# A change to a kernel

A Trainium2 kernel in raw Bass. Each change is traced through the code before it is run; then its result is given, and at the end why.

## The inputs

The reference program's inputs, by name, type and shape:

~~~text
x: float32 [12500, 128]
src: int32 [200000]
dst: int32 [200000]
edge_attr_4: float32 [200000, 4]
edge_weight: float32 [200000]
node_vec1: float32 [12500, 1]
L0_gnn_sc_ws: float32 [32, 32]
L0_gnn_sc_wv: float32 [32, 32]
L0_gnn_lin1_ws: float32 [32, 32]
L0_gnn_lin1_wv: float32 [32, 32]
L0_gnn_fc_w1: float32 [8, 64]
L0_gnn_fc_w2: float32 [64, 64]
L0_gnn_fc_w3: float32 [64, 128]
L0_gnn_lin2_ws: float32 [64, 32]
L0_gnn_lin2_wv: float32 [64, 32]
L0_gnn_alpha_w: float32 [64, 1]
~~~

## The kernel

This version passes the check below. Parts that the changes do not touch are left out, as marked.

~~~python
from contextlib import ExitStack
import numpy as np
import concourse.bass as bass
from concourse import mybir
F32 = mybir.dt.float32
I32 = mybir.dt.int32
ALU = mybir.AluOpType
ACT = mybir.ActivationFunctionType
AX_X = mybir.AxisListType.X
P = 128
NODES, DIM = 12500, 128
EDGES = 200000
MUL, RBF, HID = 32, 8, 64
CUTOFF = 6.0
EPS = 1e-5
TILES = 6
GROUP = TILES * P
SLOTS = 4
QUAD = SLOTS * GROUP
ITERS = EDGES // QUAD
assert EDGES - ITERS * QUAD <= GROUP
HALF = QUAD // 2
SEGS = 16
SEG = QUAD // SEGS
UNIT = 2 * SEG
UNITS = HALF // UNIT
EDGES_PAD = (ITERS + 2) * QUAD
DCOLS = EDGES_PAD // P
GROUPS = (ITERS + 1) * SLOTS
OFFSET = [(u % 2) * HALF + (u // 2) * GROUP for u in range(SLOTS)]
NO_NODE = 1 << 20
NBLK = -(-NODES // P)
NB = 4
STEPS = NBLK // NB
REST = NBLK - STEPS * NB
REST_ROWS = [min(P, NODES - (STEPS * NB + j) * P) for j in range(REST)]
MSG = 8 * MUL
COLS = MSG + 1
TINY = 2e-5
FAR = 65536.0
ROUND = 1.5 * 2 ** 23
TURN = float(np.nextafter(np.float32(2 * np.pi), np.float32(0)))
# ... lines 43 to 45 left out
def gnn_kernel(nc, x, src, dst, sh, dist, node_vec, sc_ws, sc_wv, lin1_ws, lin1_wv,
               fc_w1, fc_w2, fc_w3, lin2_ws, lin2_wv, alpha_w, out):
    lin_table = nc.dram_tensor("lin_table", [NODES, DIM], F32, kind="Internal").ap()
    sc_table = nc.dram_tensor("sc_table", [NODES, DIM], F32, kind="Internal").ap()
    a_table = nc.dram_tensor("a_table", [EDGES_PAD], F32, kind="Internal").ap()
    q_table = nc.dram_tensor("q_table", [EDGES_PAD], F32, kind="Internal").ap()
    key_table = nc.dram_tensor("key_table", [GROUPS * GROUP], F32, kind="Internal").ap()
# ... lines 53 to 55 left out
        lo = (STEPS * NB + j) * P
        return table[lo:lo + REST_ROWS[j], :]
    def group_blocks():
        return [(b, min(P, GROUPS - b * P)) for b in range(-(-GROUPS // P))]
    GB = len(group_blocks())
    def edges(i, u):
        return bass.ds(i * QUAD + OFFSET[u], GROUP)
    with ExitStack() as top:
        def sb(name, shape, dt=F32, ctx=top):
            return ctx.enter_context(nc.sbuf_tensor(name, shape, dt))
        agg = sb("agg", [P, (NBLK + 1) * COLS])
        ident = sb("ident", [P, P])
# ... lines 68 to 78 left out
        win_lo = sb("win_lo", [P, GB])
# ... lines 80 to 86 left out
        with ExitStack() as st:
            def s1(name, shape, dt=F32):
                return sb(name, shape, dt, st)
            def sem(name):
                return st.enter_context(nc.semaphore(name))
            XB, OB = 6, 3
            xq = s1("xq", [P, XB, NB, DIM])
            bn = s1("bn", [P, XB, NB, 6])
            mean_var = s1("mean_var", [P, XB, NB, 2])
            eps = s1("eps", [P, 1])
            std = s1("std", [P, XB, NB])
            rstd = s1("rstd", [P, XB, NB])
            shift = s1("shift", [P, XB, NB])
# ... lines 100 to 131 left out
            psT = st.enter_context(nc.psum_tensor("psT", [P, 2, NB * P], F32))
            psN = st.enter_context(nc.psum_tensor("psN", [P, 2, NB, 2 * DIM], F32))
            psW = st.enter_context(nc.psum_tensor("psW", [P, 512], F32))
            psA = st.enter_context(nc.psum_tensor("psA", [P, 512], F32))
# ... lines 136 to 139 left out
            w_nodes_in, w_edges_in, a_out, q_out, wv_landed, first_src = sem("w_nodes_in"), sem("w_edges_in"), sem("a_out"), sem("q_out"), sem("wv_landed"), sem("first_src")
            zeroed, shaped, iotas, ones_set = sem("zeroed"), sem("shaped"), sem("iotas"), sem("ones_set")
# ... lines 142 to 144 left out
            attr_turned, attr_ready = sem("attr_turned"), sem("attr_ready")
            const_step, win_step, spread, span_row = sem("const_step"), sem("win_step"), sem("spread"), sem("span_row")
            abs_ready, dist_step, cos_ready = sem("abs_ready"), sem("dist_step"), sem("cos_ready")
            agg_zero, diag_ready, w_sc_in, w_sc_done, eps_set, dst_real = (
                sem("agg_zero"), sem("diag_ready"), sem("w_sc_in"), sem("w_sc_done"), sem("eps_set"), sem("dst_real"))
            UNROLL = XB
            LOOPS = (STEPS - UNROLL) // UNROLL
            PEELED = LOOPS * UNROLL
            with nc.Block() as block:
                @block.sync
                def _(sp):
                    def load_x(t, j):
# ... lines 157 to 167 left out
                    for b, n in group_blocks():
                        sp.dma_start(dst_i[0:n, b, :], dst[b * P * GROUP:(b * P + n) * GROUP].rearrange("(g e) -> g e", e=GROUP)).then_inc(dst_in[b], 16)
                    sp.wait_ge(zeroed, 1)
                    sp.dma_start(attr_raw[0:NBLK - 1, :], node_vec[0:(NBLK - 1) * P, :].rearrange("(b p) o -> b (p o)", p=P)).then_inc(attr_in, 16)
                    sp.dma_start(attr_raw[NBLK - 1:NBLK, 0:NODES - (NBLK - 1) * P],
                                 node_vec[(NBLK - 1) * P:, :].rearrange("(b p) o -> b (p o)", b=1)).then_inc(attr_in, 16)
                    sp.dma_start(d_in[:], dist.rearrange("(p c) -> p c", p=P)).then_inc(dist_in, 16)
                    for j in range(XB):
                        load_x(0, j)
                    for half in range(2):
                        rows = slice(half * HID, (half + 1) * HID)
                        sp.dma_start(wv_in[rows, :], lin2_wv).then_inc(wv_landed, 16)
                    sp.wait_ge(dist_step, 1)
                    sp.dma_start(a_table.rearrange("(p c) -> p c", p=P), a_all[:]).then_inc(a_out, 16)
                    sp.wait_ge(zeroed, 7)
                    for s in range(SEGS):
                        half, q = s // (SEGS // 2), s % (SEGS // 2)
# ... lines 185 to 222 left out
                def _(pool):
                    pool.memset(attr_raw[:], 0.0).then_inc(zeroed, 1)
                    pool.memset(w_nodes[:], 0.0).then_inc(zeroed, 1)
                    pool.memset(w_sc[:], 0.0).then_inc(zeroed, 1)
                    pool.memset(ident[:], 0.0).then_inc(zeroed, 1)
                    pool.memset(w1[:], 0.0).then_inc(zeroed, 1)
                    pool.memset(w2[:], 0.0).then_inc(zeroed, 1)
                    pool.memset(w_lin2[:], 0.0).then_inc(zeroed, 1)
                    pool.memset(eps[:], EPS).then_inc(eps_set, 1)
                    pool.memset(ones[:], 1.0).then_inc(ones_set, 1)
                    pool.memset(sel_one[:], 1.0).then_inc(ones_set, 1)
                    pool.memset(least[:], 0.0).then_inc(ones_set, 1)
                    pool.memset(span[:], 0.0).then_inc(ones_set, 1)
                    pool.wait_ge(zeroed, 4)
                    pool.affine_select(out=ident[:], in_=ident[:], compare_op=ALU.not_equal, fill=1.0, base=0,
                                       pattern=[[-1, P]], channel_multiplier=1).then_inc(shaped, 1)
                    pool.iota(iota_i[:], pattern=[[1, P]], base=1, channel_multiplier=0).then_inc(iotas, 1)
                    pool.iota(part_i[:], pattern=[[0, 1]], base=0, channel_multiplier=1).then_inc(iotas, 1)
                    pool.iota(freq_i[:], pattern=[[0, SEGS], [1, RBF]], base=1, channel_multiplier=0).then_inc(iotas, 1)
                    pool.wait_ge(ones_set, 2)
                    pool.affine_select(out=sel_one[:], in_=sel_one[:], compare_op=ALU.is_ge, fill=0.0, base=0,
                                       pattern=[[1, P]], channel_multiplier=-RBF).then_inc(shaped, 1)
                    pool.wait_ge(shaped, 2)
                    pool.affine_select(out=sel_one[:], in_=sel_one[:], compare_op=ALU.is_ge, fill=0.0, base=RBF - 1,
                                       pattern=[[-1, P]], channel_multiplier=RBF).then_inc(shaped, 1)
                    pool.memset(agg[:], 0.0).then_inc(agg_zero, 1)
                    def normalize(t, j, blocks=NB):
                        n, b = t * UNROLL + j, j % 2
                        pool.wait_ge(shift_ready, n + 1)
                        at_least(pool, transposed, n - 1)
                        pool.nop(nofuse=True)
                        for k in range(blocks):
                            last = pool.tensor_scalar(h[:, b, k, :], xq[:, j % XB, k, :], rstd[:, j % XB, k:k + 1], shift[:, j % XB, k:k + 1],
                                                      ALU.mult, ALU.add)
                        last.then_inc(h_ready, 1)
                    for j in range(UNROLL):
                        normalize(0, j)
                        if j == 1:
                            pool.wait_ge(dist_step, 2)
                            pool.tensor_scalar(d_abs[:], turns[:], 1.0, ROUND, ALU.mult, ALU.add).then_inc(dist_step, 1)
                        if j == 2:
                            pool.wait_ge(dist_step, 3)
                            pool.tensor_scalar(d_abs[:], d_abs[:], 1.0, -ROUND, ALU.mult, ALU.add).then_inc(dist_step, 1)
                        if j == 3:
                            pool.wait_ge(dist_step, 4)
                            pool.tensor_tensor(turns[:], d_abs[:], turns[:], ALU.subtract).then_inc(dist_step, 1)
                    with pool.Fori(1, LOOPS) as t:
                        for j in range(UNROLL):
                            normalize(t, j)
                    for n in range(PEELED, STEPS + 1):
                        normalize(n // UNROLL, n % UNROLL, NB if n < STEPS else REST)
                        if n == PEELED:
                            pool.wait_ge(cos_ready, 1)
                            pool.tensor_scalar(turns[:], turns[:], 0.5, 0.5, ALU.mult, ALU.add).then_inc(dist_step, 1)
                    pool.wait_ge(dist_step, 8)
                    pool.dma_start(q_table.rearrange("(p c) -> p c", p=P), turns[:]).then_inc(q_out, 16)
                @block.scalar
                def _(act):
                    def sqrt(t, j):
                        n, b = t * UNROLL + j, j % XB
                        act.wait_ge(aggr_done, n * NB + NB)
                        at_least(act, rstd_ready, n - XB + 1)
                        act.activation(std[:, b, :], mean_var[:, b, :, 1], ACT.Sqrt, bias=eps[:, 0:1]).then_inc(std_ready, 1)
                    def copy_hT(t, j, blocks=NB):
                        n, b = t * UNROLL + j, j % 2
# ... lines 288 to 299 left out
                    def step(t, j):
                        n = t * UNROLL + j
                        ahead = not isinstance(n, int)
                        if ahead or n + 3 <= STEPS:
                            sqrt(t, j + 3)
                        if ahead or n + 1 <= STEPS:
                            copy_hT(t, j + 1, NB if ahead or n + 1 < STEPS else REST)
                        evacuate(t, j, NB if ahead or n < STEPS else REST)
                    for b, n in group_blocks():
                        act.wait_ge(dst_in[b], 16)
                        act.activation(dst_f[0:n, b, :], dst_i[0:n, b, :], ACT.Copy).then_inc(dst_real, 1)
                    act.wait_ge(dist_in, 16)
                    act.activation(d_abs[:], d_in[:], ACT.Abs).then_inc(abs_ready, 1)
                    act.wait_ge(zeroed, 3)
                    for w, ws, wv, landed in ((w_nodes, lin1_ws, lin1_wv, w_nodes_in), (w_sc, sc_ws, sc_wv, w_sc_in)):
                        act.dma_start(w[0:MUL, 0:MUL], ws).then_inc(landed, 16)
                        for m in range(3):
                            lo = (m + 1) * MUL
                            act.dma_start(w[MUL + m:DIM:3, lo:lo + MUL], wv).then_inc(landed, 16)
                    act.wait_ge(eps_set, 1)
                    sqrt(0, 0)
                    sqrt(0, 1)
                    sqrt(0, 2)
                    copy_hT(0, 0)
                    act.wait_ge(attr_ready, 2)
                    for j in range(UNROLL):
                        step(0, j)
                    act.wait_ge(dist_step, 5)
                    act.activation(turns[:], turns[:], ACT.Sin, scale=-TURN).then_inc(cos_ready, 1)
                    with act.Fori(1, LOOPS) as t:
                        for j in range(UNROLL):
                            step(t, j)
# ... lines 332 to 334 left out
                def _(pe):
                    def turn(t, j, blocks=NB):
                        n, b = t * UNROLL + j, j % 2
                        pe.wait_ge(h_ready, n + 1)
                        at_least(pe, hT_ready, n - 1)
                        for k in range(blocks):
                            last = pe.transpose(psT[:, b, k * P:(k + 1) * P], h[:, b, k, :], ident[:])
                        last.then_inc(transposed, 1)
                    def product(t, j, blocks=NB):
                        n, b = t * UNROLL + j, j % 2
                        pe.wait_ge(hT_ready, n + 1)
                        at_least(pe, evacuated, n - 1)
                        for k in range(blocks):
                            last = pe.matmul(psN[:, b, k, :], hT[:, b, k * P:(k + 1) * P], w_nodes[:], start=True, stop=True)
                        last.then_inc(nodes_done, 1)
                    pe.wait_ge(shaped, 1)
                    pe.wait_ge(attr_in, 32)
                    pe.transpose(psA[:, 0:NBLK], attr_raw[:], ident[0:NBLK, 0:NBLK]).then_inc(attr_turned, 1)
                    pe.wait_ge(ones_set, 1)
                    pe.wait_ge(diag_ready, GB)
                    for b, n in group_blocks():
                        last = pe.matmul(psW[:, b * P:b * P + n], ones[0:n, :], base_diag[0:n, b, 0:n], start=True, stop=True)
                    last.then_inc(spread, 1)
                    pe.wait_ge(win_step, 7 * GB + 1)
                    pe.wait_ge(attr_ready, 2)
                    pe.matmul(psA[0:1, 0:P], widest[:], ident[:], start=True, stop=True).then_inc(span_row, 1)
                    turn(0, 0)
                    pe.wait_ge(w_nodes_in, 16 * 4)
                    pe.wait_ge(w_sc_done, 2)
                    for j in range(UNROLL):
                        turn(0, j + 1)
                        product(0, j)
                    with pe.Fori(1, LOOPS) as t:
                        for j in range(UNROLL):
                            turn(t, j + 1)
                            product(t, j)
                    for n in range(PEELED, STEPS + 1):
                        if n < STEPS:
                            turn(n // UNROLL, n % UNROLL + 1, NB if n + 1 < STEPS else REST)
                        product(n // UNROLL, n % UNROLL, NB if n < STEPS else REST)
                @block.vector
                def _(dve):
# ... lines 377 to 389 left out
                    def stats(t, j, blocks=NB):
                        n, b = t * UNROLL + j, j % XB
                        landed = 16 * (t + j // XB + 1)
                        dve.wait_ge(x_in[j % XB], landed if blocks == NB else landed - 16 + 16 * REST)
                        for k in range(NB):
                            dve.bn_stats(bn[:, b, k, :], xq[:, j % XB, k, :]).then_inc(bn_done, 1)
                        dve.wait_ge(bn_done, n * NB + NB)
                        dve.nop(nofuse=True)
                        for k in range(NB):
                            dve.bn_aggr(mean_var[:, b, k, :], bn[:, b, k, :]).then_inc(aggr_done, 1)
                    def scales(t, j):
                        n, b = t * UNROLL + j, j % XB
                        dve.wait_ge(std_ready, n + 1)
                        at_least(dve, h_ready, n - XB + 1)
                        dve.reciprocal(rstd[:, b, :], std[:, b, :]).then_inc(rstd_ready, 1)
                        dve.wait_ge(rstd_ready, n + 1)
                        dve.scalar_tensor_tensor(out=shift[:, b, :], in0=mean_var[:, b, :, 0], scalar=-1.0, in1=rstd[:, b, :],
                                                 op0=ALU.mult, op1=ALU.mult).then_inc(shift_ready, 1)
                    def step(t, j):
                        n = t * UNROLL + j
                        ahead = not isinstance(n, int)
                        if ahead or n + 1 <= STEPS:
                            scales(t, j + 1)
                        if ahead or n + 4 <= STEPS:
                            stats(t, j + 4, NB if ahead or n + 4 < STEPS else REST)
                    win = 0
                    dve.wait_ge(ones_set, 4)
                    for b, n in group_blocks():
                        dve.wait_ge(dst_real, b + 1)
                        dve.tensor_scalar(dst_i[0:n, b, :], dst_i[0:n, b, :], P - 1, None, ALU.bitwise_and).then_inc(win_step, 1)
                        dve.tensor_reduce(least[0:n, b:b + 1], dst_f[0:n, b, :], AX_X, ALU.min).then_inc(win_step, 1)
                        dve.scalar_tensor_tensor(out=row1[0:n, b, :], in0=dst_f[0:n, b, :], scalar=float(NODES), in1=dst_f[0:n, b, :],
                                                 op0=ALU.is_lt, op1=ALU.mult).then_inc(win_step, 1)
                        dve.wait_ge(win_step, win + 3)
                        dve.tensor_reduce(most[0:n, b:b + 1], row1[0:n, b, :], AX_X, ALU.max).then_inc(win_step, 1)
                        dve.wait_ge(win_step, win + 4)
                        dve.tensor_scalar(row1[0:n, b, :], dst_i[0:n, b, :], 1.0, None, ALU.add).then_inc(win_step, 1)
                        dve.tensor_scalar(least[0:n, b:b + 1], least[0:n, b:b + 1], float(NODES - 1), None, ALU.min).then_inc(win_step, 1)
                        dve.wait_ge(win_step, win + 6)
                        dve.tensor_tensor(span[0:n, b:b + 1], most[0:n, b:b + 1], least[0:n, b:b + 1], ALU.subtract).then_inc(win_step, 1)
                        dve.tensor_scalar(base_diag[0:n, b, :], ident[0:n, :], least[0:n, b:b + 1], None, ALU.mult).then_inc(diag_ready, 1)
                        win += 7
                    dve.wait_ge(win_step, win)
                    dve.tensor_reduce(widest[:], span[:], AX_X, ALU.max).then_inc(win_step, 1)
                    dve.tensor_scalar(win_lo[:], least[:], float(-P), None, ALU.add).then_inc(win_step, 1)
                    dve.wait_ge(attr_turned, 1)
                    dve.tensor_scalar(attr_lin[:], psA[:, 0:NBLK], float(MUL ** -0.5), None, ALU.mult).then_inc(attr_ready, 1)
                    dve.tensor_scalar(attr_lin2[:], psA[:, 0:NBLK], float((2 * MUL) ** -0.5), None, ALU.mult).then_inc(attr_ready, 1)
                    dve.wait_ge(abs_ready, 1)
                    dve.tensor_scalar(a_all[:], d_abs[:], TINY, FAR, ALU.max, ALU.min).then_inc(dist_step, 1)
                    dve.wait_ge(dist_step, 1)
                    dve.tensor_scalar(turns[:], a_all[:], 1.0 / (2 * CUTOFF), 0.25, ALU.mult, ALU.add).then_inc(dist_step, 1)
                    stats(0, 0)
                    stats(0, 1)
                    stats(0, 2)
                    scales(0, 0)
                    def by_m(t):
                        return t.rearrange("p (c m) -> p m c", m=3)
                    dve.wait_ge(w_sc_in, 16 * 4)
                    dve.tensor_copy(w_nodes[:, DIM:DIM + MUL], w_sc[:, 0:MUL]).then_inc(w_sc_done, 1)
                    dve.tensor_copy(by_m(w_nodes[:, DIM + MUL:]), w_sc[:, MUL:].rearrange("p (m c) -> p m c", m=3)).then_inc(w_sc_done, 1)
                    dve.wait_ge(wv_landed, 16 * 2)
                    for c, half, m in ((0, 1, 0), (1, 0, 1), (1, 1, 2)):
                        rows = slice(half * HID, (half + 1) * HID)
                        dve.tensor_copy(by_m(w_lin2[rows, c, MUL:DIM])[:, m, :], wv_in[rows, :]).then_inc(w_sc_done, 1)
                    stats(0, 3)
                    def reciprocal(part, parts=4):
                        cols = slice(part * DCOLS // parts, (part + 1) * DCOLS // parts)
                        dve.reciprocal(a_all[:, cols], a_all[:, cols]).then_inc(recip_ready, 1)
                    def places():
                        dve.wait_ge(spread, 1)
                        dve.tensor_copy(base_i[:], psW[:, 0:GROUPS]).then_inc(win_step, 1)
                        dve.wait_ge(win_step, win + 3)
                        dve.tensor_scalar(off_i[:], base_i[:], P - 1, None, ALU.bitwise_and).then_inc(win_step, 1)
                        dve.tensor_scalar(blk0_i[:], base_i[0:1, :], 7, None, ALU.logical_shift_right).then_inc(win_step, 1)
                        dve.wait_ge(win_step, win + 4)
                        dve.tensor_copy(at_hi[:], off_i[:]).then_inc(win_step, 1)
                        dve.wait_ge(win_step, win + 6)
                        dve.tensor_scalar(at_lo[:], at_hi[:], part_f[:, 0:1], None, ALU.is_le).then_inc(win_step, 1)
                        dve.tensor_scalar(at_hi[:], at_hi[:], part_f[:, 0:1], None, ALU.is_gt).then_inc(win_step, 1)
                        dve.tensor_scalar(blk_f[:], blk0_i[:], -1.0, None, ALU.add).then_inc(win_step, 1)
                        dve.wait_ge(span_row, 1)
                        dve.tensor_reduce(span_max[:], psA[0:1, 0:P], AX_X, ALU.max).then_inc(win_step, 1)
                        dve.wait_ge(win_step, win + 10)
                        dve.tensor_copy(span_i[:], span_max[:]).then_inc(win_step, 1)
                        dve.wait_ge(win_step, win + 11)
                        dve.tensor_scalar(more_i[:], span_i[:], 7, None, ALU.logical_shift_right).then_inc(win_step, 1)
                        dve.wait_ge(win_step, win + 12)
                        dve.tensor_scalar(passes_i[:], more_i[:], 1.0, None, ALU.add).then_inc(win_step, 1)
                    for j in range(UNROLL):
                        step(0, j)
                        if j == 0:
                            dve.wait_ge(a_out, 16)
                            reciprocal(0)
                        if j == 3:
                            reciprocal(1)
                    with dve.Fori(1, LOOPS) as t:
                        for j in range(UNROLL):
                            step(t, j)
                    for n in range(PEELED, STEPS + 1):
                        step(n // UNROLL, n % UNROLL)
                        if n == PEELED:
                            reciprocal(2)
                        if n == PEELED + 1:
                            places()
                        if n == PEELED + 2:
                            reciprocal(3)
                        if n == PEELED + 4:
                            dve.wait_ge(dist_step, 6)
                            dve.scalar_tensor_tensor(out=turns[:], in0=d_in[:], scalar=CUTOFF, in1=turns[:],
                                                     op0=ALU.is_le, op1=ALU.mult).then_inc(dist_step, 1)
                            dve.wait_ge(dist_step, 7)
                            dve.wait_ge(recip_ready, 4)
                            dve.tensor_tensor(turns[:], turns[:], a_all[:], ALU.mult).then_inc(dist_step, 1)
                    dve.wait_ge(w_edges_in, 16 * (SEGS + 6))
                    dve.wait_ge(const_step, 7)
                    dve.tensor_scalar(w1[:], w1[:], row_scale[:, 0:1], float(CUTOFF / np.pi), ALU.mult, ALU.mult).then_inc(const_step, 1)
                    dve.tensor_scalar(w3[:], w3[:], float(HID ** -0.5), None, ALU.mult).then_inc(const_step, 1)
        passes = nc.values_load(passes_i[0:1, 0:1], min_val=1, max_val=NBLK)
        with ExitStack() as st:
# ... lines 510 to 512 left out
            def sem(name):
                sems.append(st.enter_context(nc.semaphore(name)))
                return sems[-1]
# ... lines 516 to 533 left out
            ps_rbf = st.enter_context(nc.psum_tensor("ps_rbf", [P, 2, 256], F32))
            ps_h1 = st.enter_context(nc.psum_tensor("ps_h1", [P, 2, 512], F32))
            ps_h2 = st.enter_context(nc.psum_tensor("ps_h2", [P, 2, 512], F32))
            ps_w = st.enter_context(nc.psum_tensor("ps_w", [P, 8 * P], F32))
            ps_agg = st.enter_context(nc.psum_tensor("ps_agg", [P, 512], F32))
# ... lines 539 to 572 left out
                    def _(sp):
                        def load_src(i, u):
                            sp.dma_start(src_ix[:, u, :], src[edges(i, u)].rearrange("(p j) -> p j", j=TILES)).then_inc(src_in[u], 16)
                        def load_harm(i, u):
                            sp.dma_start(harm[:, u], sh[edges(i, u), :].rearrange("(p j) m -> p j m", j=TILES)).then_inc(harm_in[u], 16)
                        def load_key(i, u):
                            sp.dma_start(key[:, u, :], key_table[edges(i, u)].rearrange("(p j) -> p j", j=TILES)).then_inc(key_in[u], 16)
                        def load_aq(i):
                            for k, table in enumerate((a_table, q_table)):
                                sp.dma_start(aq[:, k, :], table[bass.ds(i * QUAD, QUAD)].rearrange("(s c) -> s c", s=SEGS)).then_inc(aq_in, 16)
                        load_aq(0)
                        for u in range(SLOTS):
                            load_harm(0, u)
                        for b, n in group_blocks():
                            sp.wait_ge(key_step, 3 + 2 * (b + 1))
                            sp.dma_start(key_table[b * P * GROUP:(b * P + n) * GROUP].rearrange("(g e) -> g e", e=GROUP),
                                         key_all[0:n, b, :]).then_inc(key_out, 16)
                        sp.wait_ge(key_out, 16 * GB)
                        for u in range(SLOTS):
                            load_key(0, u)
                        sp.wait_ge(rbf_spread, 1)
                        load_aq(1)
                        with sp.Fori(0, ITERS) as i:
                            for u in range(SLOTS):
                                sp.wait_ge(gathered[u], 16 * TILES * (i + 1))
                                load_src(i + 1, u)
                                if u == 1:
                                    sp.wait_ge(rbf_spread, i + 2)
                                    load_aq(i + 2)
                                sp.wait_ge(msg_ready, i * SLOTS + u + 1)
                                load_key(i + 1, u)
                                load_harm(i + 1, u)
                        sp.wait_ge(gathered[0], 16 * TILES * (ITERS + 1))
                        for u in range(SLOTS):
                            sp.wait_ge(src_in[u], 16 * ITERS)
                            load_src(0, u)
                        sp.wait_ge(aq_in, 32 * (ITERS + 2))
                        for u in range(SLOTS):
                            sp.wait_ge(src_in[u], 16 * (ITERS + 1))
                            sp.wait_ge(key_in[u], 16 * (ITERS + 1))
                            sp.wait_ge(harm_in[u], 16 * (ITERS + 1))
                    @block.gpsimd
                    def _(pool):
                        def gather(i, u, first=False):
                            if not first:
                                pool.wait_ge(src_in[u], 16 * i)
                                pool.wait_ge(w_s_ready, i * SLOTS + u - SLOTS + 1)
                                pool.nop(nofuse=True)
                            for j in range(TILES):
                                pool.indirect_dma_start(
                                    lin_g[:, u, j, :], None, lin_table,
                                    bass.IndirectOffsetOnAxis(ap=src_ix[:, u, j:j + 1], axis=0)).then_inc(gathered[u], 16)
                        for u in range(SLOTS):
                            gather(0, u, first=True)
                        with pool.Fori(1, ITERS) as i:
                            for u in range(SLOTS):
                                gather(i, u)
                        gather(ITERS, 0)
# ... lines 631 to 838 left out
        with ExitStack() as st:
            def s3(name, shape, dt=F32):
                return sb(name, shape, dt, st)
            def sem(name):
                return st.enter_context(nc.semaphore(name))
            IN = 4
# ... lines 845 to 856 left out
            ps_aT = st.enter_context(nc.psum_tensor("ps_aT", [P, 2, 2, NB * P], F32))
            ps_l2 = st.enter_context(nc.psum_tensor("ps_l2", [P, 2, NB, 256], F32))
# ... lines 859 to 864 left out
            PRE = IN
            LOOPS = (STEPS - 3 - PRE) // IN
            AFTER = PRE + IN * LOOPS
# ... lines 868 to 888 left out
                def _(sp):
                    def load(n, i):
                        if blocks_of(n) == NB:
                            sp.dma_start(x3[:, i], node_rows(x, n)).then_inc(in3[i], 16)
                            sp.dma_start(sc3[:, i], node_rows(sc_table, n)).then_inc(in3[i], 16)
                        else:
                            for r in range(REST):
                                sp.dma_start(x3[0:REST_ROWS[r], i, r], rest_rows(x, r)).then_inc(in3[i], 16)
                                sp.dma_start(sc3[0:REST_ROWS[r], i, r], rest_rows(sc_table, r)).then_inc(in3[i], 16)
                    def body(n, i):
                        b = i % 2
                        sp.wait_ge(new_ready, n + 1)
                        if blocks_of(n) == NB:
                            sp.dma_start(node_rows(out, n), new[:, b]).then_inc(out3[b], 16)
                        else:
                            for r in range(REST):
                                sp.dma_start(rest_rows(out, r), new[0:REST_ROWS[r], b, r]).then_inc(out3[b], 16)
                        if within(n + IN):
                            load(n + IN, i)
                    for i in range(IN):
                        load(i, i)
                    steps(sp, body)
                    for b in range(2):
                        whole = len(range(b, STEPS, 2))
                        sp.wait_ge(out3[b], 16 * (whole + (REST if b == STEPS % 2 else 0)))
                @block.vector
                def _(dve):
                    def update(n, i):
                        if not within(n):
                            return
                        k, b = blocks_of(n), i % 2
                        dve.wait_ge(alpha_ready, n + 1)
                        dve.tensor_tensor(gain[:, b, 0:k], alpha[:, b, 0:k], scale[:, bass.ds(n * NB, k)], ALU.mult).then_inc(gain_ready, 1)
                        dve.wait_ge(in3[i], loads(n, i))
                        at_least(dve, new_ready, n - 1)
                        dve.wait_ge(gain_ready, n + 1)
                        for j in range(k):
                            last = dve.scalar_tensor_tensor(out=layer[:, b, j, :], in0=ps_l2[:, b, j, 0:DIM], scalar=gain[:, b, j:j + 1],
                                                            in1=sc3[:, i, j, :], op0=ALU.mult, op1=ALU.add)
                        last.then_inc(layer_ready, 1)
                    def copy_low(n, b):
                        if not within(n):
                            return
                        k = blocks_of(n)
                        dve.wait_ge(aT_done, n + 1)
                        at_least(dve, l2_done, n - 1)
                        dve.tensor_copy(aggT[:, b, 0, 0:k * P], ps_aT[:, b, 0, 0:k * P]).then_inc(aT_lo, 1)
                    def body(n, i):
                        k, b = blocks_of(n), i % 2
                        copy_low(n + 1, 1 - b)
                        update(n - 1, (i - 1) % IN)
                        dve.wait_ge(l2_done, n + 1)
                        at_least(dve, alpha_ready, n - 1)
                        dve.tensor_tensor(pre[:, b, 0:k], ps_l2[:, b, 0:k, DIM], scale[:, bass.ds(n * NB, k)], ALU.mult).then_inc(pre_ready, 1)
                    counts = agg[:, 0:NBLK * COLS].rearrange("p (b c) -> p b c", c=COLS)[:, :, MSG]
                    dve.tensor_scalar(count[:], counts, 1.0, None, ALU.max).then_inc(count_ready, 1)
                    dve.wait_ge(count_ready, 1)
                    dve.reciprocal(inv[:], count[:]).then_inc(inv_ready, 1)
                    dve.wait_ge(inv_ready, 1)
                    dve.tensor_tensor(scale[:], inv[:], attr_lin2[:], ALU.mult).then_inc(scale_ready, 1)
                    dve.wait_ge(scale_ready, 1)
                    copy_low(0, 0)
                    steps(dve, body)
                    update(STEPS, STEPS % IN)
                @block.scalar
                def _(act):
                    def copy_sums(n, b):
                        if not within(n):
                            return
                        k = blocks_of(n)
                        at_least(act, aT_done, n - 1)
                        act.activation(sums[:, b, 0:k, :], agg_step(n)[:, :, 0:MSG], ACT.Copy).then_inc(sums_copied, 1)
                    def copy_high(n, b):
                        if not within(n):
                            return
                        k = blocks_of(n)
                        act.wait_ge(aT_done, n + 1)
                        at_least(act, l2_done, n - 1)
                        act.activation(aggT[:, b, 1, 0:k * P], ps_aT[:, b, 1, 0:k * P], ACT.Copy).then_inc(aT_hi, 1)
                    def body(n, i):
                        k, b = blocks_of(n), i % 2
                        copy_high(n + 1, 1 - b)
                        copy_sums(n + 3, 1 - b)
                        act.wait_ge(pre_ready, n + 1)
                        at_least(act, gain_ready, n - 1)
                        act.activation(alpha[:, b, 0:k], pre[:, b, 0:k], ACT.Tanh).then_inc(alpha_ready, 1)
                    copy_sums(0, 0)
                    copy_sums(1, 1)
                    copy_high(0, 0)
                    copy_sums(2, 0)
                    steps(act, body)
                @block.tensor
                def _(pe):
                    def turn(n, b):
                        if not within(n):
                            return
                        pe.wait_ge(sums_copied, n + 1)
                        at_least(pe, aT_lo, n - 1)
                        at_least(pe, aT_hi, n - 1)
                        for j in range(blocks_of(n)):
                            for c in range(2):
                                last = pe.transpose(ps_aT[:, b, c, j * P:(j + 1) * P], sums[:, b, j, c * P:(c + 1) * P], ident[:])
                        last.then_inc(aT_done, 1)
                    def body(n, i):
                        b = i % 2
                        pe.wait_ge(aT_lo, n + 1)
                        pe.wait_ge(aT_hi, n + 1)
                        at_least(pe, layer_ready, n - 1)
                        for j in range(blocks_of(n)):
                            cols = slice(j * P, (j + 1) * P)
                            for c in range(2):
                                last = pe.matmul(ps_l2[:, b, j, 0:DIM + 1], aggT[:, b, c, cols], w_lin2[:, c, :], start=(c == 0), stop=(c == 1))
                        last.then_inc(l2_done, 1)
                        turn(n + 2, b)
                    turn(0, 0)
                    turn(1, 1)
                    steps(pe, body)
                @block.gpsimd
                def _(pool):
                    def body(n, i):
                        k, b = blocks_of(n), i % 2
                        pool.wait_ge(layer_ready, n + 1)
                        at_least(pool, out3[b], n // 2 * 16 if isinstance(n, int) else (n - b) * 8)
                        pool.tensor_tensor(new[:, b, 0:k], layer[:, b, 0:k], x3[:, i, 0:k], ALU.add).then_inc(new_ready, 1)
                    steps(pool, body)
def kernel(x, src, dst, edge_attr_4, edge_weight, node_vec1, L0_gnn_sc_ws, L0_gnn_sc_wv, L0_gnn_lin1_ws, L0_gnn_lin1_wv,
# ... lines 1015 to 1029 left out
    for name, a in inputs.items():
        arrays[f"in_{name}"] = np.ascontiguousarray(a)
        args.append(nc.dram_tensor(f"in_{name}", arrays[f"in_{name}"].shape, mybir.dt.from_np(arrays[f"in_{name}"].dtype),
                                   kind="ExternalInput").ap())
    args.append(nc.dram_tensor("out_dram", (NODES, DIM), F32, kind="ExternalOutput").ap())
# ... lines 1035 to 1037 left out
~~~

## The check

Each version is built for the chip and then run in the instruction-level simulator with its race detector on. The run must end, and the outputs must be finite and agree with the reference within bounds. A version can fail by a data race, a semaphore race, a deadlock, NaN or inf, wrong values, a read of memory that it has not written, or a refusal by the build. The simulator fills memory that was never written with NaN and refuses most reads of bytes that still belong to an earlier tile.

## Change 1, to the kernel above

~~~diff
--- before.py
+++ after.py
@@ -93,6 +93,7 @@
             xq = s1("xq", [P, XB, NB, DIM])
             bn = s1("bn", [P, XB, NB, 6])
             mean_var = s1("mean_var", [P, XB, NB, 2])
+            zero = s1("zero", [P, 1])
             eps = s1("eps", [P, 1])
             std = s1("std", [P, XB, NB])
             rstd = s1("rstd", [P, XB, NB])
@@ -145,11 +146,16 @@
             attr_turned, attr_ready = sem("attr_turned"), sem("attr_ready")
             const_step, win_step, spread, span_row = sem("const_step"), sem("win_step"), sem("spread"), sem("span_row")
             abs_ready, dist_step, cos_ready = sem("abs_ready"), sem("dist_step"), sem("cos_ready")
-            agg_zero, diag_ready, w_sc_in, w_sc_done, eps_set, dst_real = (
-                sem("agg_zero"), sem("diag_ready"), sem("w_sc_in"), sem("w_sc_done"), sem("eps_set"), sem("dst_real"))
+            agg_zero, diag_ready, w_sc_in, w_sc_done, zero_set, dst_real = (
+                sem("agg_zero"), sem("diag_ready"), sem("w_sc_in"), sem("w_sc_done"), sem("zero_set"), sem("dst_real"))
             UNROLL = XB
+            AGG = (NBLK + 1) * COLS
+            ZERO_ACT = AGG // 8
+            ZERO_FIRST = AGG // 2
             LOOPS = (STEPS - UNROLL) // UNROLL
             PEELED = LOOPS * UNROLL
+            RECIP = DCOLS // (PEELED - UNROLL)
+            assert RECIP * (PEELED - UNROLL) == DCOLS
             with nc.Block() as block:
                 @block.sync
                 def _(sp):
@@ -174,6 +180,12 @@
                     sp.dma_start(d_in[:], dist.rearrange("(p c) -> p c", p=P)).then_inc(dist_in, 16)
                     for j in range(XB):
                         load_x(0, j)
+                    sp.wait_ge(zeroed, 3)
+                    for w, ws, wv, landed in ((w_nodes, lin1_ws, lin1_wv, w_nodes_in), (w_sc, sc_ws, sc_wv, w_sc_in)):
+                        sp.dma_start(w[0:MUL, 0:MUL], ws).then_inc(landed, 16)
+                        for m in range(3):
+                            lo = (m + 1) * MUL
+                            sp.dma_start(w[MUL + m:DIM:3, lo:lo + MUL], wv).then_inc(landed, 16)
                     for half in range(2):
                         rows = slice(half * HID, (half + 1) * HID)
                         sp.dma_start(wv_in[rows, :], lin2_wv).then_inc(wv_landed, 16)
@@ -228,7 +240,8 @@
                     pool.memset(w1[:], 0.0).then_inc(zeroed, 1)
                     pool.memset(w2[:], 0.0).then_inc(zeroed, 1)
                     pool.memset(w_lin2[:], 0.0).then_inc(zeroed, 1)
-                    pool.memset(eps[:], EPS).then_inc(eps_set, 1)
+                    pool.memset(zero[:], 0.0).then_inc(zero_set, 1)
+                    pool.memset(eps[:], EPS).then_inc(zero_set, 1)
                     pool.memset(ones[:], 1.0).then_inc(ones_set, 1)
                     pool.memset(sel_one[:], 1.0).then_inc(ones_set, 1)
                     pool.memset(least[:], 0.0).then_inc(ones_set, 1)
@@ -245,7 +258,7 @@
                     pool.wait_ge(shaped, 2)
                     pool.affine_select(out=sel_one[:], in_=sel_one[:], compare_op=ALU.is_ge, fill=0.0, base=RBF - 1,
                                        pattern=[[-1, P]], channel_multiplier=RBF).then_inc(shaped, 1)
-                    pool.memset(agg[:], 0.0).then_inc(agg_zero, 1)
+                    pool.memset(agg[:, ZERO_ACT:ZERO_FIRST], 0.0).then_inc(agg_zero, 1)
                     def normalize(t, j, blocks=NB):
                         n, b = t * UNROLL + j, j % 2
                         pool.wait_ge(shift_ready, n + 1)
@@ -257,15 +270,8 @@
                         last.then_inc(h_ready, 1)
                     for j in range(UNROLL):
                         normalize(0, j)
-                        if j == 1:
-                            pool.wait_ge(dist_step, 2)
-                            pool.tensor_scalar(d_abs[:], turns[:], 1.0, ROUND, ALU.mult, ALU.add).then_inc(dist_step, 1)
-                        if j == 2:
-                            pool.wait_ge(dist_step, 3)
-                            pool.tensor_scalar(d_abs[:], d_abs[:], 1.0, -ROUND, ALU.mult, ALU.add).then_inc(dist_step, 1)
-                        if j == 3:
-                            pool.wait_ge(dist_step, 4)
-                            pool.tensor_tensor(turns[:], d_abs[:], turns[:], ALU.subtract).then_inc(dist_step, 1)
+                        lo, hi = (ZERO_FIRST + (AGG - ZERO_FIRST) * k // UNROLL for k in (j, j + 1))
+                        pool.memset(agg[:, lo:hi], 0.0).then_inc(agg_zero, 1)
                     with pool.Fori(1, LOOPS) as t:
                         for j in range(UNROLL):
                             normalize(t, j)
@@ -274,7 +280,7 @@
                         if n == PEELED:
                             pool.wait_ge(cos_ready, 1)
                             pool.tensor_scalar(turns[:], turns[:], 0.5, 0.5, ALU.mult, ALU.add).then_inc(dist_step, 1)
-                    pool.wait_ge(dist_step, 8)
+                    pool.wait_ge(dist_step, 7)
                     pool.dma_start(q_table.rearrange("(p c) -> p c", p=P), turns[:]).then_inc(q_out, 16)
                 @block.scalar
                 def _(act):
@@ -308,24 +314,18 @@
                     for b, n in group_blocks():
                         act.wait_ge(dst_in[b], 16)
                         act.activation(dst_f[0:n, b, :], dst_i[0:n, b, :], ACT.Copy).then_inc(dst_real, 1)
+                    act.wait_ge(zero_set, 2)
+                    act.activation(agg[:, 0:ZERO_ACT], zero[:].to_broadcast([P, ZERO_ACT]), ACT.Copy).then_inc(agg_zero, 1)
                     act.wait_ge(dist_in, 16)
                     act.activation(d_abs[:], d_in[:], ACT.Abs).then_inc(abs_ready, 1)
-                    act.wait_ge(zeroed, 3)
-                    for w, ws, wv, landed in ((w_nodes, lin1_ws, lin1_wv, w_nodes_in), (w_sc, sc_ws, sc_wv, w_sc_in)):
-                        act.dma_start(w[0:MUL, 0:MUL], ws).then_inc(landed, 16)
-                        for m in range(3):
-                            lo = (m + 1) * MUL
-                            act.dma_start(w[MUL + m:DIM:3, lo:lo + MUL], wv).then_inc(landed, 16)
-                    act.wait_ge(eps_set, 1)
-                    sqrt(0, 0)
-                    sqrt(0, 1)
-                    sqrt(0, 2)
+                    act.wait_ge(dist_step, 4)
+                    act.activation(turns[:], turns[:], ACT.Sin, scale=-TURN).then_inc(cos_ready, 1)
+                    for j in range(3):
+                        sqrt(0, j)
                     copy_hT(0, 0)
                     act.wait_ge(attr_ready, 2)
                     for j in range(UNROLL):
                         step(0, j)
-                    act.wait_ge(dist_step, 5)
-                    act.activation(turns[:], turns[:], ACT.Sin, scale=-TURN).then_inc(cos_ready, 1)
                     with act.Fori(1, LOOPS) as t:
                         for j in range(UNROLL):
                             step(t, j)
@@ -347,23 +347,26 @@
                         for k in range(blocks):
                             last = pe.matmul(psN[:, b, k, :], hT[:, b, k * P:(k + 1) * P], w_nodes[:], start=True, stop=True)
                         last.then_inc(nodes_done, 1)
+                    def spread_windows():
+                        pe.wait_ge(ones_set, 1)
+                        pe.wait_ge(diag_ready, GB)
+                        for b, n in group_blocks():
+                            last = pe.matmul(psW[:, b * P:b * P + n], ones[0:n, :], base_diag[0:n, b, 0:n], start=True, stop=True)
+                        last.then_inc(spread, 1)
+                        pe.wait_ge(win_step, 7 * GB + 1)
+                        pe.wait_ge(attr_ready, 2)
+                        pe.matmul(psA[0:1, 0:P], widest[:], ident[:], start=True, stop=True).then_inc(span_row, 1)
                     pe.wait_ge(shaped, 1)
                     pe.wait_ge(attr_in, 32)
                     pe.transpose(psA[:, 0:NBLK], attr_raw[:], ident[0:NBLK, 0:NBLK]).then_inc(attr_turned, 1)
-                    pe.wait_ge(ones_set, 1)
-                    pe.wait_ge(diag_ready, GB)
-                    for b, n in group_blocks():
-                        last = pe.matmul(psW[:, b * P:b * P + n], ones[0:n, :], base_diag[0:n, b, 0:n], start=True, stop=True)
-                    last.then_inc(spread, 1)
-                    pe.wait_ge(win_step, 7 * GB + 1)
-                    pe.wait_ge(attr_ready, 2)
-                    pe.matmul(psA[0:1, 0:P], widest[:], ident[:], start=True, stop=True).then_inc(span_row, 1)
                     turn(0, 0)
                     pe.wait_ge(w_nodes_in, 16 * 4)
                     pe.wait_ge(w_sc_done, 2)
                     for j in range(UNROLL):
                         turn(0, j + 1)
                         product(0, j)
+                        if j == 2:
+                            spread_windows()
                     with pe.Fori(1, LOOPS) as t:
                         for j in range(UNROLL):
                             turn(t, j + 1)
@@ -412,9 +415,8 @@
                             scales(t, j + 1)
                         if ahead or n + 4 <= STEPS:
                             stats(t, j + 4, NB if ahead or n + 4 < STEPS else REST)
-                    win = 0
-                    dve.wait_ge(ones_set, 4)
-                    for b, n in group_blocks():
+                    def windows(b):
+                        n, win = group_blocks()[b][1], 7 * b
                         dve.wait_ge(dst_real, b + 1)
                         dve.tensor_scalar(dst_i[0:n, b, :], dst_i[0:n, b, :], P - 1, None, ALU.bitwise_and).then_inc(win_step, 1)
                         dve.tensor_reduce(least[0:n, b:b + 1], dst_f[0:n, b, :], AX_X, ALU.min).then_inc(win_step, 1)
@@ -428,20 +430,31 @@
                         dve.wait_ge(win_step, win + 6)
                         dve.tensor_tensor(span[0:n, b:b + 1], most[0:n, b:b + 1], least[0:n, b:b + 1], ALU.subtract).then_inc(win_step, 1)
                         dve.tensor_scalar(base_diag[0:n, b, :], ident[0:n, :], least[0:n, b:b + 1], None, ALU.mult).then_inc(diag_ready, 1)
-                        win += 7
-                    dve.wait_ge(win_step, win)
-                    dve.tensor_reduce(widest[:], span[:], AX_X, ALU.max).then_inc(win_step, 1)
-                    dve.tensor_scalar(win_lo[:], least[:], float(-P), None, ALU.add).then_inc(win_step, 1)
+                    def widest_span():
+                        win = 7 * GB
+                        dve.wait_ge(win_step, win)
+                        dve.tensor_reduce(widest[:], span[:], AX_X, ALU.max).then_inc(win_step, 1)
+                        dve.tensor_scalar(win_lo[:], least[:], float(-P), None, ALU.add).then_inc(win_step, 1)
+                    def angles():
+                        dve.wait_ge(abs_ready, 1)
+                        dve.tensor_scalar(a_all[:], d_abs[:], TINY, FAR, ALU.max, ALU.min).then_inc(dist_step, 1)
+                        dve.wait_ge(dist_step, 1)
+                        dve.tensor_scalar(turns[:], a_all[:], 1.0 / (2 * CUTOFF), 0.25, ALU.mult, ALU.add).then_inc(dist_step, 1)
+                        dve.wait_ge(dist_step, 2)
+                        dve.tensor_scalar(d_abs[:], turns[:], ROUND, None, ALU.add).then_inc(dist_step, 1)
+                        dve.wait_ge(dist_step, 3)
+                        dve.scalar_tensor_tensor(out=turns[:], in0=d_abs[:], scalar=ROUND, in1=turns[:],
+                                                 op0=ALU.subtract, op1=ALU.subtract).then_inc(dist_step, 1)
+                    dve.wait_ge(ones_set, 4)
+                    windows(0)
                     dve.wait_ge(attr_turned, 1)
                     dve.tensor_scalar(attr_lin[:], psA[:, 0:NBLK], float(MUL ** -0.5), None, ALU.mult).then_inc(attr_ready, 1)
                     dve.tensor_scalar(attr_lin2[:], psA[:, 0:NBLK], float((2 * MUL) ** -0.5), None, ALU.mult).then_inc(attr_ready, 1)
-                    dve.wait_ge(abs_ready, 1)
-                    dve.tensor_scalar(a_all[:], d_abs[:], TINY, FAR, ALU.max, ALU.min).then_inc(dist_step, 1)
-                    dve.wait_ge(dist_step, 1)
-                    dve.tensor_scalar(turns[:], a_all[:], 1.0 / (2 * CUTOFF), 0.25, ALU.mult, ALU.add).then_inc(dist_step, 1)
                     stats(0, 0)
                     stats(0, 1)
+                    angles()
                     stats(0, 2)
+                    stats(0, 3)
                     scales(0, 0)
                     def by_m(t):
                         return t.rearrange("p (c m) -> p m c", m=3)
@@ -452,11 +465,8 @@
                     for c, half, m in ((0, 1, 0), (1, 0, 1), (1, 1, 2)):
                         rows = slice(half * HID, (half + 1) * HID)
                         dve.tensor_copy(by_m(w_lin2[rows, c, MUL:DIM])[:, m, :], wv_in[rows, :]).then_inc(w_sc_done, 1)
-                    stats(0, 3)
-                    def reciprocal(part, parts=4):
-                        cols = slice(part * DCOLS // parts, (part + 1) * DCOLS // parts)
-                        dve.reciprocal(a_all[:, cols], a_all[:, cols]).then_inc(recip_ready, 1)
                     def places():
+                        win = 7 * GB
                         dve.wait_ge(spread, 1)
                         dve.tensor_copy(base_i[:], psW[:, 0:GROUPS]).then_inc(win_step, 1)
                         dve.wait_ge(win_step, win + 3)
@@ -476,30 +486,29 @@
                         dve.tensor_scalar(more_i[:], span_i[:], 7, None, ALU.logical_shift_right).then_inc(win_step, 1)
                         dve.wait_ge(win_step, win + 12)
                         dve.tensor_scalar(passes_i[:], more_i[:], 1.0, None, ALU.add).then_inc(win_step, 1)
+                    between = (lambda: windows(1), lambda: windows(2), widest_span, places)
                     for j in range(UNROLL):
                         step(0, j)
-                        if j == 0:
-                            dve.wait_ge(a_out, 16)
-                            reciprocal(0)
-                        if j == 3:
-                            reciprocal(1)
+                        if j < len(between):
+                            between[j]()
+                    dve.wait_ge(a_out, 16)
                     with dve.Fori(1, LOOPS) as t:
                         for j in range(UNROLL):
                             step(t, j)
+                            cols = bass.ds((t * UNROLL + (j - UNROLL)) * RECIP, RECIP)
+                            dve.reciprocal(a_all[:, cols], a_all[:, cols]).then_inc(recip_ready, 1)
                     for n in range(PEELED, STEPS + 1):
                         step(n // UNROLL, n % UNROLL)
                         if n == PEELED:
-                            reciprocal(2)
+                            dve.wait_ge(cos_ready, 1)
+                            dve.tensor_scalar(turns[:], turns[:], 0.5, 0.5, ALU.mult, ALU.add).then_inc(dist_step, 1)
                         if n == PEELED + 1:
-                            places()
-                        if n == PEELED + 2:
-                            reciprocal(3)
-                        if n == PEELED + 4:
-                            dve.wait_ge(dist_step, 6)
+                            dve.wait_ge(dist_step, 5)
                             dve.scalar_tensor_tensor(out=turns[:], in0=d_in[:], scalar=CUTOFF, in1=turns[:],
                                                      op0=ALU.is_le, op1=ALU.mult).then_inc(dist_step, 1)
-                            dve.wait_ge(dist_step, 7)
-                            dve.wait_ge(recip_ready, 4)
+                        if n == PEELED + 3:
+                            dve.wait_ge(dist_step, 6)
+                            dve.wait_ge(recip_ready, PEELED - UNROLL)
                             dve.tensor_tensor(turns[:], turns[:], a_all[:], ALU.mult).then_inc(dist_step, 1)
                     dve.wait_ge(w_edges_in, 16 * (SEGS + 6))
                     dve.wait_ge(const_step, 7)
~~~

### Trace

1. Hunks in order.
 - `zero` [P,1] is added in SBUF.
 - `eps_set` becomes `zero_set`. `AGG`, `ZERO_ACT`, `ZERO_FIRST`, `RECIP` and an assert appear.
 - Sync takes over the `w_nodes`/`w_sc` loads behind `zeroed` 3.
 - Pool: memset of `zero`; the `agg` memset is split into 1+6 pieces; three `turns`/`d_abs` operations go; the `q_out` wait falls from 8 to 7.
 - Scalar: zeroes the head of `agg`, and `Sin` moves ahead of the first `sqrt` behind `dist_step` 4.
 - Tensor: `spread_windows` moves to j == 2.
 - Vector: `windows(b)`, `widest_span`, `angles` and `places` are interleaved; reciprocals move into the loop; the cosine scaling is added, and mask and product are renumbered.

2. Constants. NBLK = 98, STEPS = 24, REST = 2, UNROLL = 6, LOOPS = 18//6 = 3, PEELED = 18. ITERS = 65, EDGES_PAD = 67·3072 = 205824, DCOLS = 1608. RECIP = 1608//12 = 134 and 134·12 = 1608, so the assert holds. `Fori(1, LOOPS)` covers t = 1, 2, since the peeled part begins at 18. Columns start at (t·6 + j − 6)·134: 0 for t=1 j=0, 804 for t=2 j=0, and 1474 up to 1608 for the last. All columns are covered once, giving 12 increments, which matches `recip_ready, PEELED - UNROLL`.

3. `agg` zeroing. AGG = 99·257 = 25443, ZERO_ACT = 3180, ZERO_FIRST = 12721. Scalar writes 0..3180, pool 3180..12721, then six pieces of 12722 columns end at 25443. The ranges are disjoint. `zero` is written before `act.wait_ge(zero_set, 2)`, which also covers `eps`. SBUF is legal for both engines. Any wait on `agg_zero` lies in left-out lines, so nothing is concluded about its count.

4. Weight loads on sync. Do they still follow the memsets? The first three `zeroed` increments are `attr_raw`, `w_nodes`, `w_sc`, and `sp.wait_ge(zeroed, 3)` precedes the loads. Readers wait for 64 on `w_sc_in` and `w_nodes_in`, four loads of 16 each. That line closes the order.

5. Start-up cycles. Scalar now stops at `dist_step` 4 before `sqrt(0, 0)`. Vector reaches `angles` after `windows(0)`, the `attr_lin` pair and two `stats`; it needs `dst_real` 1, `attr_turned`, x loads and `abs_ready`. Scalar issues the three `dst_f` copies and `Abs` before its new wait, and the tensor transpose behind `attr_turned` needs only `shaped` and `attr_in`. `scales(0, 0)`, which needs `std_ready`, comes after `angles`. No cycle appears there.

6. `spread_windows` at j == 2 needs `diag_ready` 3 and `win_step` 22. GROUPS = 264 gives blocks of 128, 128, 8, so GB = 3. Vector runs `windows(1)` after step 0, `windows(2)` after step 1 and `widest_span` after step 2. Step 2 needs `scales(0, 3)`, hence `std_ready` 4, which Scalar supplies in its step 0. `places` follows step 3 and waits for `spread`; the tensor engine before that point needs `h_ready` 4, which rests on `scales(0, 3)` already issued. `win` = 21: widest 22, `win_lo` 23, `base_i` 24 = win + 3, as waited. The refill lines of the x slots are left out. The visible chain advances.

7. `angles`. Increments of `dist_step` are `a_all` 1, `turns` 2, `d_abs` 3, `turns` 4, each followed by a wait for the value it needs. The write of `d_abs` at 3 follows its reader at 1. `(d_abs − ROUND) − turns` equals the removed pair of operations. `Sin` follows at 4 and signals `cos_ready`. The DMA out of `a_all` is covered by `dve.wait_ge(a_out, 16)` before the first reciprocal overwrites it.

8. Scaling of the cosine. Vector at n == PEELED = 18 now issues `dve.wait_ge(cos_ready, 1)` and `dve.tensor_scalar(turns[:], turns[:], 0.5, 0.5, ...)`. Was the pool's copy removed? The hunk around `pool.wait_ge(dist_step, 7)` shows as unchanged context `pool.wait_ge(cos_ready, 1)` and `pool.tensor_scalar(turns[:], turns[:], 0.5, 0.5, ALU.mult, ALU.add).then_inc(dist_step, 1)`. Both remain, so two engines read and write all of `turns` in place.

9. Does anything order the two? Each waits for `cos_ready` 1, long since reached. Pool is past `normalize` 18, which needs `shift_ready` 19; Vector supplied that in step 17. Vector in step 18 runs `scales` for 19, whose reuse guard is `h_ready` of about 19 − 6 + 1 = 14, and `stats` for 22. The guard concerns pool work four steps earlier. In the other direction, `shift_ready` 20 comes from `scales(19)`, which precedes Vector's scaling, and pool's next wait comes after its own scaling. No printed wait runs from either scaling to the other. The Trainium skill's architecture page says engines run in parallel, synchronise only through semaphores, and that unsynchronised access to the same memory is a hazard. The port lock between the two engines arbitrates ports; it supplies no semaphore edge.

10. What follows. `dist_step` stands at 4, then the two scalings bring 5 and 6 in either order. `dve.wait_ge(dist_step, 5)` needs only one of the two increments, so the mask may also run beside pool's write. Mask makes 7, the product 8. `pool.wait_ge(dist_step, 7)` may pass on the mask, so the DMA to `q_table` can read `turns` before or during the product. If both scalings did land in turn, the value would be 0.25·cos + 0.75, wrong as well.

11. Which comes first? The conflict on `turns` needs only the two scalings themselves. The waits at 5 and 7 lie later in their queues, and the wrong output shows only after the layer finishes. The two scalings are unordered on every schedule.

12. Forecast: the start-up, counts and `agg` split hold on the printed lines. The retained pool scaling beside the new Vector scaling is an unordered pair of writes to `turns`, to be reported as a data race; the extra increment of `dist_step` is the next candidate, wrong values after it.

Verdict before the run: it fails with a data race (chance of passing: 3 in 100).

### Result

The version failed with a data race.

~~~text
RaceCondition: Single-core race (core 0)
READ(turns) without proper synchronization with prior op WRITE(turns) which is Pool instruction #108, but this READ is only synchronized with Pool instructions through #99.
Prior Instruction I-458 :  PL TensorScalarPtr wait:S[cos_ready]>=1 out=[dt.float32@turns_set:[[1608, 128], [1, 1608]]] in=[dt.float32@turns_set:[[1608, 128], [1, 1608]], 0.5, 0.5] op0=AluOpType.mult reverse0=False op1=AluOpType.add reverse1=False apply_transpose=False is_tensor_scalar_addr=False is_scalar_tensor_tensor=False is_tensor_tensor_scan=False negate_second_output=False  update:S[dist_step]++1
Current Instruction I-1646 : DVE TensorScalarPtr wait:S[cos_ready]>=1 out=[dt.float32@turns_set:[[1608, 128], [1, 1608]]] in=[dt.float32@turns_set:[[1608, 128], [1, 1608]], 0.5, 0.5] op0=AluOpType.mult reverse0=False op1=AluOpType.add reverse1=False apply_transpose=False is_tensor_scalar_addr=False is_scalar_tensor_tensor=False is_tensor_tensor_scan=False negate_second_output=False  update:S[dist_step]++1
~~~

## Trying a fix

Steps 8 to 10 found it: prior I-458 is Pool's retained scaling of `turns`, instruction #108, and I-1646 is Vector's new one, synchronized with Pool only through #99. The repair removes Pool's copy, because Vector's waits at 5 and 6 count a single scaling.

~~~diff
--- before.py
+++ after.py
@@ -278,7 +278,4 @@
                     for n in range(PEELED, STEPS + 1):
                         normalize(n // UNROLL, n % UNROLL, NB if n < STEPS else REST)
-                        if n == PEELED:
-                            pool.wait_ge(cos_ready, 1)
-                            pool.tensor_scalar(turns[:], turns[:], 0.5, 0.5, ALU.mult, ALU.add).then_inc(dist_step, 1)
                     pool.wait_ge(dist_step, 7)
                     pool.dma_start(q_table.rearrange("(p c) -> p c", p=P), turns[:]).then_inc(q_out, 16)
~~~

With one scaling left, `dist_step` goes 4, 5, 6, 7 through scaling, mask and product, all on Vector behind `cos_ready`, so the waits at 5, 6 and 7 each name one operation and the `q_table` DMA follows the product. The removal adds no operation. The remaining risk is a fault hidden behind this stop, chiefly a left-out wait on `agg_zero`, whose eight increments now come from two engines; that weighs little. Chance of passing: 88 in 100.

The patched version passed the check.

The run confirms that one scaling suffices and that the renumbered `dist_step` waits hold; the patched version was not run on a chip. The patch cures the fault: it finishes the move of the scaling to Vector and gives up no part of the change. The "left-out wait on `agg_zero`" named before the run was a guess at lines not printed, and the pass does not show whether such a wait exists.

## Why change 1 failed

The deciding rule is in the Trainium skill's architecture page: engines run in parallel and synchronise only through semaphores. Before the change only Pool scaled `turns`, and Vector's mask waited for that scaling at `dist_step` 6.

A chip would be harmed: with two increments, the mask's `dve.wait_ge(dist_step, 5)` may pass while Pool's scaling still runs, and even serial scalings would give 0.25·cos + 0.75 (not run).

The trace in hindsight. Step 8 decided it, by noticing that Pool's scaling survives as a context line, and step 9 showed that no printed wait joins the two. One slip in step 9: "pool work four steps earlier". `h_ready` 14 is reached by `normalize` 13, five steps before 18; the conclusion stands.

Step 10 is false about the DMA. Pool reaches `pool.wait_ge(dist_step, 7)` only after `normalize` 24, which waits for `shift_ready` 25. Vector gives that in step 23, after the product at `PEELED + 3` = 21, so the `q_table` DMA cannot pass the product.

The result settles the race. The extra increment of `dist_step` that step 10 counts follows from the same lines and is absent from the patched version; its consequences were not run separately. Step 6 left the refill lines open and step 3 the readers of `agg_zero`; the pass of the patched version speaks for both in the simulator only.

To carry over. When a change moves an operation from one engine to another, check that the old copy is really deleted, not standing as context, and recount every wait on the semaphore it increments.
